# A change to a kernel

A Trainium2 kernel in raw Bass. Each change is traced through the code before it is run; then its result is given, and at the end why.

## The inputs

From the reference program:

~~~python
kernel_name = 'mk_conv_preact_d4_conv_nhwc128_r2_e324a9'
~~~

The reference program's inputs, by name, type and shape:

~~~text
x: float32 [1, 256, 256, 64]
L0_conv_mask: float32 [1, 256, 256]
L0_conv_norm_w: float32 [64]
L0_conv_norm_b: float32 [64]
L0_conv_w_left: float32 [64, 64]
L0_conv_w_right: float32 [64, 64]
L0_conv_w_lgate: float32 [64, 64]
L0_conv_w_rgate: float32 [64, 64]
L0_conv_w_ogate: float32 [64, 64]
L0_conv_onorm_w: float32 [64]
L0_conv_onorm_b: float32 [64]
L0_conv_w_out: float32 [64, 64]
L1_conv_norm_a: float32 [64]
L1_conv_norm_b: float32 [64]
L1_conv_Wl: float32 [64, 64]
L1_conv_bl: float32 [64]
L1_conv_Wr: float32 [64, 64]
L1_conv_br: float32 [64]
L1_conv_Wlg: float32 [64, 64]
L1_conv_blg: float32 [64]
L1_conv_Wrg: float32 [64, 64]
L1_conv_brg: float32 [64]
L1_conv_Wog: float32 [64, 64]
L1_conv_bog: float32 [64]
L1_conv_on_a: float32 [64]
L1_conv_on_b: float32 [64]
L1_conv_Wo: float32 [64, 64]
L1_conv_bo: float32 [64]
L2_conv_mask: float32 [1, 256, 256]
L2_conv_w_a_p: float32 [64, 64]
L2_conv_b_a_p: float32 [64]
L2_conv_w_a_g: float32 [64, 64]
L2_conv_b_a_g: float32 [64]
L2_conv_w_b_p: float32 [64, 64]
L2_conv_b_b_p: float32 [64]
L2_conv_w_b_g: float32 [64, 64]
L2_conv_b_b_g: float32 [64]
L2_conv_w_g: float32 [64, 64]
L2_conv_b_g: float32 [64]
L2_conv_w_z: float32 [64, 64]
L2_conv_b_z: float32 [64]
L2_conv_ln_in_scale: float32 [64]
L2_conv_ln_in_bias: float32 [64]
L2_conv_ln_out_scale: float32 [64]
L2_conv_ln_out_bias: float32 [64]
L3_conv_ln_in_g: float32 [64]
L3_conv_ln_in_b: float32 [64]
L3_conv_ln_out_g: float32 [64]
L3_conv_ln_out_b: float32 [64]
L3_conv_Wl: float32 [64, 64]
L3_conv_bl: float32 [64]
L3_conv_Wr: float32 [64, 64]
L3_conv_br: float32 [64]
L3_conv_Wo: float32 [64, 64]
L3_conv_bo: float32 [64]
L3_conv_Wlg: float32 [64, 64]
L3_conv_blg: float32 [64]
L3_conv_Wrg: float32 [64, 64]
L3_conv_brg: float32 [64]
L3_conv_Wog: float32 [64, 64]
L3_conv_bog: float32 [64]
~~~

## The kernel

This version passes the check below. Parts that the changes do not touch are left out, as marked.

~~~python
from contextlib import ExitStack
import concourse.bass as bass
from concourse import mybir
F32 = mybir.dt.float32
BF16 = mybir.dt.bfloat16
F16 = mybir.dt.float16
ALU = mybir.AluOpType
ACT = mybir.ActivationFunctionType
P = 128
N = 256
C = 64
HALF = 32
NT = N // P
BLK = 16
COLS = 2048
NCH = N * N // 2 // COLS
# ... lines 17 to 23 left out
LAYERS = [
# ... lines 25 to 29 left out
K_CENTER, K_MEAN, K_GROUP, K_IDENT, K_DROP, K_LAST, K_SIDE, K_CENTER_OUT, K_END = \
# ... lines 31 to 49 left out
def build(nc, x_in, masks, consts, params, out):
    ctx = ExitStack()
    with ctx:
        def sb(name, shape, dt=F32):
            return ctx.enter_context(nc.sbuf_tensor(name, shape, dt))
# ... lines 55 to 64 left out
        LR = sb("LR", [P, NT, C, N])
# ... lines 66 to 68 left out
        class Arena:
            def __init__(self, at=0):
                self.at = at
            def take(self, cols):
                v = flat[:, self.at:self.at + cols]
                self.at += cols
                assert self.at <= NT * C * N
                return v
        kept0 = sb("kept0", [P, HALF * N])
        obuf = [kept0[:, i * 16 * 256:(i + 1) * 16 * 256] for i in range(2)]
        xh_b = [[obuf[h // 2][:, at:at + COLS // 2].bitcast(F16) for at in (h % 2 * COLS, h % 2 * COLS + COLS // 2)]
                for h in range(4)]
        squares = [sb(f"squares{i}", [P, 4 * N]) for i in range(2)]
        rings = [[sb(f"{name}s", [P, 2 * BANK])[:, :], square[:, :]] for name, square in zip(("sig", "msg"), squares)]
        sig, msg = ([v[:, i * 256:(i + 1) * 256].rearrange("p (c m) -> p c m", c=C) for v in ring for i in range(4)]
                    for ring in rings)
        sum1 = sb("sum1", [P, NT, 2 * N])
        sum2 = sb("sum2", [P, NT, 2 * N])
# ... lines 87 to 94 stand in the diff
        small = sb("small", [P, 16])
        stats = sb("stats", [P, 4 * NCH, 6])
# ... lines 97 to 99 left out
        ones1 = sb("ones1", [1, P])
        eps1 = sb("eps1", [P, 1])
        epso = sb("epso", [P, 1])
        epsx = sb("epsx", [P, 1])
# ... lines 104 to 111 left out
        prep = sem("prep")
# ... lines 113 to 135 left out
        summed = sem("summed")
        sums_cleared = sem("sums_cleared")
        turned = sem("turned")
# ... lines 139 to 142 left out
        gate_ready = sem("gate_ready")
        tokens_ready = sem("tokens_ready")
        mean_off = sem("mean_off")
        gated_ready = sem("gated_ready")
        x_ready = sem("x_ready")
        stats_taken = sem("stats_taken")
        summed_up = sem("summed_up")
        moment = sem("moment")
# ... lines 151 to 154 left out
        def advance(*counts):
            for sem_, n in counts:
                sem_.n += n
        K = lambda c, rows=P: kst[0:rows, c:c + P]
        def vector_of(number):
            return lambda i, rows=P: prms[number % 2][0:rows, W_VEC + i:W_VEC + i + 1]
        def load_parameters(sp, number):
            sp.dma_start(prms[number % 2][:, :], params[number]).then_inc(prep.s, 16)
            if LAYERS[number]["masked"]:
                sp.dma_start(mask_sb[:, :, :], masks[number // 2]).then_inc(prep.s, 16)
        with nc.Block() as block:
            @block.sync
            def _(sp):
                for s in sems:
                    sp.sem_inc(s.s, CREDIT)
                sp.dma_start(kst[:, :], consts).then_inc(prep.s, 16)
                load_parameters(sp, 0)
                sp.wait_ge(prep.s, prep.n + 48)
# ... lines 173 to 178 left out
        def unrolled(steps, *stages):
            for k in range(steps + max(lag for _, lag in stages)):
                for run, lag in stages:
                    if 0 <= k - lag < steps:
                        run(k - lag)
# ... lines 184 to 219 left out
        def load_xh_chunk(sp, n, h, k_is_b):
            for s in range(2):
# ... lines 222 to 227 stand in the diff
            wfold, blast, wout_w = (rings[0][0][:, a:a + n] for a, n in ((0, 320), (320, P), (448, P)))
            wfold, blast = wfold[0:C, :], blast[0:C, :]
# ... lines 230 to 232 left out
            def project_pe(pe):
                pe.wait_ge(folded.s, folded.n + (3 if late else 2))
                pe.matmul(projected_w, K(K_DROP, C), wfold, start=True, stop=False)
                pe.matmul(projected_w, blast, w_cat, start=False, stop=False)
                pe.matmul(projected_w, K(K_LAST, 1), prm[0:1, W_BIAS:W_BIAS + 320],
                          start=False, stop=True).then_inc(weights.s, 1)
                if late:
                    pe.matmul(centered_w, K(K_CENTER_OUT), wout_w, start=True, stop=True)
                    pe.matmul(biased_w, w_out, vec(V_OB), start=True, stop=True).then_inc(late_folded.s, 1)
            def turn_pe(pe):
                pe.wait_ge(weights.s, weights.n + 4)
                pe.transpose(most_row, most, K(K_IDENT)).then_inc(weights.s, 1)
# ... lines 245 to 250 left out
            def start(dve):
                dve.tensor_scalar(wfold, w_cat, vec(V_NW, C), None, ALU.mult).then_inc(folded.s, 1)
                dve.tensor_scalar(blast, K(K_LAST, C), vec(V_NB, C), None, ALU.mult).then_inc(folded.s, 1)
                if late:
                    dve.tensor_scalar(wout_w, w_out, vec(V_OW), None, ALU.mult).then_inc(folded.s, 1)
# ... lines 256 to 261 left out
            def row(dve):
                if late:
                    dve.wait_ge(late_folded.s, late_folded.n + 1)
                    dve.tensor_copy(wout_c[:, :], centered_w).then_inc(late_folded.s, 1)
                    dve.tensor_tensor(bias_c, biased_w, vec(V_BO), ALU.add).then_inc(late_folded.s, 1)
                dve.wait_ge(weights.s, weights.n + 5)
                dve.reduce_max(small[0:1, 9:10], most_row, mybir.AxisListType.X).then_inc(weights.s, 1)
            def rest(dve):
# ... lines 270 to 275 left out
                dve.tensor_scalar(most, scale, X_SCALE, None, ALU.mult).then_inc(weights.s, 1)
                dve.tensor_scalar(wproj, wproj, scale, None, ALU.mult).then_inc(weights.s, 1)
                dve.wait_ge(weights.s, weights.n + 11)
                dve.reciprocal(unscale, most).then_inc(weights.s, 1)
                dve.tensor_copy(whigh[:, :], wproj).then_inc(weights.s, 1)
                dve.wait_ge(weights.s, weights.n + 13)
                dve.tensor_tensor(wlow[:, :], wproj, whigh[:, :], ALU.subtract).then_inc(weights.s, 1)
                dve.wait_ge(weights.s, weights.n + 14)
                for part, w in enumerate((whigh, wlow)):
                    dve.tensor_tensor(wog[part][:, :].rearrange("p (h s) -> p h s" if late else "p (s h) -> p h s", s=2),
                                      w[:, 256:320].unsqueeze(2).broadcast_to([P, C, 2]),
                                      kst[:, K_SIDE:K_SIDE + 2].unsqueeze(1).broadcast_to([P, C, 2]),
                                      ALU.mult).then_inc(weights.s, 1)
            return project_pe, turn_pe, spread_pe, on_act, start, copy, greatest, row, rest
        def advance_fold(number):
            advance((weights, 16), (folded, 2))
            if not LAYERS[number]["gate_first"]:
                advance((folded, 1), (late_folded, 3))
# ... lines 294 to 298 left out
        def load_x(sp, h, n=None):
# ... lines 300 to 302 left out
        fold_project, fold_turn, fold_spread, fold_act, fold_start, fold_copy, fold_greatest, fold_row, fold_rest = fold(0)
# ... lines 304 to 324 left out
        with nc.Block() as block:
# ... lines 326 to 367 left out
            def _(dve):
# ... lines 369 to 376 left out
                def count(i, k):
# ... lines 378 to 383 left out
        def prepare(number, layer):
# ... lines 385 to 388 left out
            with nc.Block() as block:
                @block.tensor
                def _(pe):
                    pe.wait_ge(step.s, step.n + 1)
                    pe.matmul(bank(0)[:, 0:1], K(K_GROUP), mean, start=True, stop=True).then_inc(step.s, 1)
                    pe.wait_ge(step.s, step.n + 4)
                    pe.matmul(bank(1)[:, 0:1], K(K_GROUP), second, start=True, stop=True).then_inc(step.s, 1)
                    pe.wait_ge(step.s, step.n + 8)
                    pe.matmul(bank(2)[:, 0:1], K(K_CENTER), b, start=True, stop=True).then_inc(step.s, 1)
# ... lines 398 to 405 left out
                def _(dve):
                    if from_sums:
# ... lines 408 to 412 left out
                        dve.tensor_scalar(mean, total, 1.0 / TOKENS, None, ALU.mult).then_inc(step.s, 1)
                        dve.tensor_scalar(dev, total, 1.0 / TOKENS, shift, ALU.mult, ALU.add).then_inc(summed_up.s, 1)
                        dve.wait_ge(summed_up.s, summed_up.n + 3)
                        dve.scalar_tensor_tensor(second, dev, -1.0, dev, ALU.mult, ALU.mult).then_inc(summed_up.s, 1)
# ... lines 417 to 423 left out
                    dve.tensor_tensor(dev, mean, bank(0)[:, 0:1], ALU.subtract).then_inc(step.s, 1)
                    dve.wait_ge(step.s, step.n + 3)
                    dve.scalar_tensor_tensor(second, dev, dev, var, ALU.mult, ALU.add).then_inc(step.s, 1)
                    dve.wait_ge(step.s, step.n + 7)
                    dve.tensor_scalar(b, bank(0)[:, 0:1], a, -1.0, ALU.mult, ALU.mult).then_inc(step.s, 1)
                    dve.tensor_scalar(cen[:, :], K(K_CENTER), a, None, ALU.mult).then_inc(step.s, 1)
# ... lines 430 to 435 left out
        def norm(block, number, layer):
            ar = Arena(6 * COLS)
            xa = xt_chunks
            high, low = ([ar.take(COLS // 2).bitcast(F16), v[:, :, :].rearrange("p t n -> p (t n)").bitcast(F16)]
# ... lines 440 to 442 left out
            per, tiles = 64 if k_is_b else 32, 2 * NCH
# ... lines 444 to 492 left out
            def _(act):
# ... lines 494 to 497 left out
                def root(t):
                    act.wait_ge(variance.s, variance.n + t + 1)
                    act.wait_ge(rooted.s, rooted.n + t - 1)
                    act.activation(lnv[t % 2], banks[3][:, :], ACT.Ln, bias=epsx[:, :],
                                   scale=1.0 / X_SCALE ** 2).then_inc(logged.s, 1)
                    act.wait_ge(logged.s, logged.n + t + 1)
                    act.wait_ge(normed.s, normed.n + t - 3)
                    act.activation(rs[t % 4], lnv[t % 2], ACT.Exp, scale=-0.5).then_inc(rooted.s, 1)
# ... lines 506 to 513 left out
            def _(pool):
                for h in range(4):
                    pool.wait_ge(stored[h].s, stored[h].n)
                for h in range(2):
                    pool.memset(high[h][96:P, :], X_SCALE).then_inc(rows_set.s, 1)
                    pool.memset(low[h][96:P, :], 0.0).then_inc(rows_set.s, 1)
            @block.vector
            def _(dve):
                def scale(t):
                    dve.wait_ge(rooted.s, rooted.n + t + 1)
                    dve.wait_ge(lows_ready.s, lows_ready.n + t - 3)
                    dve.scalar_tensor_tensor(yc[t % 4][0:kept, :], banks[t % 3][0:kept, :], cb[0:kept, :],
                                             rs[t % 4][0:kept, :], ALU.add, ALU.mult).then_inc(normed.s, 1)
                def halve(t):
# ... lines 528 to 531 left out
                    dve.tensor_copy(high[h][0:kept, cols], yc[t % 4][0:kept, :]).then_inc(highs_ready.s, 1)
                    dve.wait_ge(highs_ready.s, highs_ready.n + t + 1)
                    dve.tensor_tensor(low[h][0:kept, cols], yc[t % 4][0:kept, :], high[h][0:kept, cols],
                                      ALU.subtract).then_inc(lows_ready.s, 1)
                dve.wait_ge(rows_set.s, rows_set.n + 4)
                for t in range(tiles + 1):
                    if t < tiles:
# ... lines 539 to 541 left out
            advance((loaded[0], 16 * NCH), (loaded[1], 16 * NCH), (stored[0], per * NCH // 2), (stored[1], per * NCH // 2),
                    (centered, 2 * NCH), (variance, 2 * NCH), (squared, 2 * NCH), (logged, 2 * NCH),
                    (rooted, 2 * NCH), (normed, 2 * NCH), (rows_set, 4), (highs_ready, 2 * NCH),
# ... lines 545 to 550 stand in the diff
            def where(n, g):
                if k_is_b:
# ... lines 553 to 555 left out
            def _(sp):
                if half == 1:
                    sp.wait_ge(stored[1].s, stored[1].n)
                    sp.wait_ge(summed.s, summed.n)
# ... lines 560 to 593 left out
            def _(act):
                if half == 0:
                    act.preload_act_table_set("sigmoid_and_others")
                with act.Fori(0, NCH // 4) as i:
                    for h in range(4):
                        for g in range(8):
                            group = 32 * i + 8 * h + g
                            act.wait_ge(projected.s, projected.n + group + 1)
                            if half == 1 and g >= 4:
                                act.wait_ge(summed.s, summed.n)
# ... lines 604 to 611 left out
            if masked:
                @block.gpsimd
                def _(pool):
                    with pool.Fori(0, NCH // 4) as i:
                        for h in range(4):
                            for g in by_pool:
# ... lines 618 to 620 left out
                                if half == 1 and g >= 4:
                                    pool.wait_ge(summed.s, summed.n)
                                pool.wait_ge(products_ready.s, products_ready.n + group - 7)
                                pool.tensor_tensor(msg[g], sig[g],
                                                   mask_sb[:, kt, bass.ds(m, 4)].unsqueeze(1).broadcast_to([P, C, 4]),
                                                   ALU.mult).then_inc(gates_masked.s, 1)
            @block.vector
            def _(dve):
# ... lines 629 to 631 left out
                with dve.Fori(0, NCH // 4) as i:
                    for h in range(4):
                        for g in range(8):
                            group = 32 * i + 8 * h + g
                            kt, m = where(4 * i + h, g)
                            if masked and g + 1 in by_vector:
# ... lines 638 to 640 left out
                                dve.tensor_tensor(msg[g + 1], sig[g + 1],
                                                  mask_sb[:, kt_v, bass.ds(m_v, 4)].unsqueeze(1).broadcast_to([P, C, 4]),
                                                  ALU.mult).then_inc(gate_masked_v.s, 1)
# ... lines 644 to 649 left out
                            dve.scalar_tensor_tensor(dest[:, kt, :, bass.ds(m, 4)],
                                                     bank(g).rearrange("p (m c) -> p c m", m=4)[:, 0:C, :],
                                                     unscale, gate[g], ALU.mult, ALU.mult) \
                                .then_inc(products_ready.s, 1)
            advance(*((landed[h], 8 * NCH) for h in range(4)), (projected, 8 * NCH), (gates_ready, 8 * NCH),
                    (products_ready, 8 * NCH))
            if masked:
                advance((gates_masked, 6 * NCH), (gate_masked_v, 2 * NCH))
        slot = lambda c: flat[:, c * COLS:(c + 1) * COLS]
        def halves(c):
            return [slot(c)[:, part * COLS // 2:(part + 1) * COLS // 2].bitcast(F16) for part in range(2)]
        def quarters(c):
            return [slot(c)[:, i * BANK:(i + 1) * BANK] for i in range(4)]
        class Homes:
            def __init__(self, number):
                layer = LAYERS[number]
# ... lines 666 to 677 stand in the diff
                self.gated = None if gate_first else quarters(15)
        def kept(ut, low):
            v = kept0[:, :] if ut == 0 else flat[:, 8 * COLS:10 * COLS] if low else flat[:, 0:HALF * N]
            return (v.bitcast(BF16)[:, 0:HALF * N] if low else v).rearrange("p (c j) -> p c j", j=N)
# ... lines 682 to 685 left out
        def load_os(sp, layer, homes, c):
            ut, vb = at(c)
            sp.dma_start(homes.os[c % 4].rearrange("p (s f) -> p s f", s=2),
                         (OSL if layer["low"] else OS)[ut, vb::8, :, :, :].rearrange("s p q f -> p s (q f)")) \
                .then_inc(landed[c % 4].s, 16)
        def load_xh(sp, layer, homes, c):
            ut, vb = at(c)
            for part in range(2):
                buf = homes.xh[c % len(homes.xh)][part]
# ... lines 695 to 700 left out
        def load_xt(sp, homes, c):
            sp.dma_start(homes.xt[c % len(homes.xt)], pair_chunk(XT, *at(c))).then_inc(loaded_xt[c % 4].s, 16)
        def contract(block, number, layer):
            low = layer["low"]
            src = LRb if low else LR
            off_a, off_b = (0, HALF) if layer["left_a"] else (HALF, 0)
# ... lines 707 to 717 stand in the diff
                        ch = 16 * cq + 4 * g + c
                        for kt in range(NT):
                            last = pe.matmul(banks[e % 3][:, c * N:(c + 1) * N],
                                             src[:, kt, off_a + ch, ut * P:(ut + 1) * P],
                                             src[:, kt, off_b + ch, :], start=kt == 0, stop=kt == NT - 1)
                    last.then_inc(contracted.s, 1)
# ... lines 724 to 729 stand in the diff
                    act.wait_ge(contracted.s, contracted.n + e + 1)
                    act.activation(by_channel[piece % 2][:, 4 * g:4 * g + 4, :, :],
# ... lines 732 to 734 left out
                    if e >= 2:
                        act.wait_ge(summed.s, summed.n + 4 * (e - 1))
# ... lines 737 to 740 left out
            def _(dve):
                dve.wait_ge(stored[1].s, stored[1].n)
# ... lines 743 to 750 stand in the diff
                        if e or two:
                            dve.wait_ge(summed.s, summed.n + 4 * e + 2 * two - 1)
                        dve.tensor_tensor(sum1[:, ut, :].rearrange("p (c v r) -> p c v r", c=2, r=16),
                                          sum1[:, ut, :].rearrange("p (c v r) -> p c v r", c=2, r=16),
                                          by_channel[piece % 2][:, 4 * g + 2 * two:4 * g + 2 * two + 2, :, :],
                                          ALU.add).then_inc(summed.s, 1)
                        if two == 0:
                            dve.wait_ge(squares_ready.s, squares_ready.n + e + 1)
                        if e or two:
                            dve.wait_ge(summed.s, summed.n + 4 * e + 2 * two)
                        dve.tensor_tensor(sum2[:, ut, :], sum2[:, ut, :],
                                          squares[e % 2][:, 2 * two * N:2 * (two + 1) * N],
# ... lines 763 to 768 stand in the diff
                        sp.wait_ge(stored[0].s, stored[0].n + 32)
                        sp.wait_ge(summed.s, summed.n + 4 * 4 * 3)
# ... lines 771 to 773 left out
                    sp.dma_start((OSL if low else OS)[ut, :, :, cq, :].rearrange("v p f -> p v f"),
                                 hold[piece % 2].rearrange("p (v f) -> p v f", v=16)) \
                        .then_inc(stored[piece % 2].s, 16)
# ... lines 777 to 802 stand in the diff
                        for kt in range(NT):
                            last = pe.matmul(banks[e % 3][:, c * N:(c + 1) * N],
                                             src[:, kt, off_a + 4 * g + c, ut * P:(ut + 1) * P],
                                             src[:, kt, off_b + 4 * g + c, :], start=kt == 0, stop=kt == NT - 1)
                    last.then_inc(contracted.s, 1)
            @block.scalar
# ... lines 809 to 817 stand in the diff
                                   ACT.Copy).then_inc(copied.s, 1)
                    act.wait_ge(copied.s, copied.n + e + 1)
                    if e >= 2:
                        act.wait_ge(summed.s, summed.n + 4 * (e - 1))
                    act.activation(squares[e % 2][:, :].rearrange("p (c j) -> p c j", c=4),
                                   keep[ut][:, 4 * g:4 * g + 4, :], ACT.Square).then_inc(squares_ready.s, 1)
# ... lines 824 to 846 stand in the diff
                        if two == 0:
                            dve.wait_ge(copied.s, copied.n + e + 1)
                        if e or two:
                            dve.wait_ge(summed.s, summed.n + 4 * e + 2 * two - 1)
                        dve.tensor_tensor(sum1[:, ut, :].rearrange("p (c j) -> p c j", c=2),
                                          sum1[:, ut, :].rearrange("p (c j) -> p c j", c=2),
                                          keep[ut][:, 4 * g + 2 * two:4 * g + 2 * two + 2, :],
                                          ALU.add).then_inc(summed.s, 1)
                        if two == 0:
                            dve.wait_ge(squares_ready.s, squares_ready.n + e + 1)
                        if e or two:
                            dve.wait_ge(summed.s, summed.n + 4 * e + 2 * two)
                        dve.tensor_tensor(sum2[:, ut, :], sum2[:, ut, :],
                                          squares[e % 2][:, 2 * two * N:2 * (two + 1) * N],
# ... lines 861 to 868 stand in the diff
                load_os(sp, layer, homes, 0)
                load_os(sp, layer, homes, 1)
                load_xh(sp, layer, homes, 0)
                load_xt(sp, homes, 0)
                if low:
                    load_os(sp, layer, homes, 2)
                    load_os(sp, layer, homes, 3)
                    load_xt(sp, homes, 1)
                else:
                    sp.wait_ge(contracted.s, contracted.n + 12)
                    load_xh(sp, layer, homes, 1)
                    load_xt(sp, homes, 1)
                    sp.wait_ge(contracted.s, contracted.n + 14)
                    load_os(sp, layer, homes, 2)
                    load_os(sp, layer, homes, 3)
                    if len(homes.xt) > 2:
                        load_xt(sp, homes, 2)
                sp.wait_ge(contracted.s, contracted.n + 16)
                for c in range(1 if low else 2, len(homes.xh)):
# ... lines 888 to 897 stand in the diff
            dve.tensor_tensor(s1, s1, t1, ALU.add).then_inc(moment.s, 1)
            dve.tensor_tensor(s2, s2, sum2[:, ut, N:2 * N], ALU.add).then_inc(moment.s, 1)
            dve.wait_ge(moment.s, n + 1)
            dve.tensor_scalar(s1, s1, 1.0 / C, None, ALU.mult).then_inc(moment.s, 1)
            dve.wait_ge(moment.s, n + 3)
            dve.tensor_tensor(t1, s1, s1, ALU.mult).then_inc(moment.s, 1)
            dve.wait_ge(moment.s, n + 4)
# ... lines 905 to 916 stand in the diff
            v = t[:, ut, 0:N].rearrange("p (s v) -> p s v", s=2)[:, :, 16 * vb:16 * vb + 16]
            return v.unsqueeze(2).broadcast_to([P, 2, channels, 16])
        def wide(v):
            return v.rearrange("p (s c v) -> p s c v", s=2, v=16)
# ... lines 921 to 927 stand in the diff
                              kept(ut, layer["low"]).rearrange("p c (s j) -> p s c j", s=2)[:, :, :, 16 * vb:16 * vb + 16],
                              token(by, c, HALF), op).then_inc(done.s, 1)
        def finish(block, number, layer):
            low, gate_first, end, homes = layer["low"], layer["gate_first"], number == len(LAYERS) - 1, Homes(number)
            k_is_b = layer["k_is_b"]
            xi, xh, nrm, nat = homes.xt, homes.xh, homes.nrm, homes.nat
            ring0, og = ([v[:, c * BANK:(c + 1) * BANK] for v in ring for c in range(2)] for ring in rings)
            aff, gated = (None, ring0) if gate_first else (ring0, homes.gated)
            n_t = [o.rearrange("p (w v) -> p w v", v=16) for o in nrm]
            turn_bank = (lambda t: bank((6, 7, 0, 1)[t % 4])) if gate_first else (lambda t: bank(6 + t % 2))
            consumed = mean_off if gate_first else normalized
            vec, wog, unscale, bias_c = vector_of(number), wogs[number % 2], unscales[number % 2], bias_cs[number % 2]
            w_out = prms[number % 2][:, W_OUT:W_OUT + P] if gate_first else wout_cs[number % 2][:, :]
            out_nat = out.rearrange("o (t a) (s v) c -> t (o a) s (v c)", t=NT, s=2)
# ... lines 942 to 948 stand in the diff
                return v.rearrange("p (g j r) -> p g j r", g=8, j=4)
            @block.sync
            def _(sp):
                def store(c):
                    ut, vb = at(c)
                    if end:
# ... lines 955 to 957 left out
                    else:
                        sp.wait_ge(x_ready.s, x_ready.n + 4 * c + 4)
                        sp.dma_start(pair_chunk(XT, ut, vb), x_of(c)).then_inc(stored[c % 4].s, 16)
                for c in range(NCH + 2):
                    if c + 4 < NCH:
                        sp.wait_ge(consumed.s, consumed.n + 2 * c + 2)
                        load_os(sp, layer, homes, c + 4)
                    if c < NCH and c + len(xh) < NCH:
                        sp.wait_ge(gate_projected.s, gate_projected.n + 4 * c + 4)
                        load_xh(sp, layer, homes, c + len(xh))
                    if end and 1 <= c <= NCH:
                        if c - 1 + len(xi) < NCH:
                            sp.wait_ge(x_ready.s, x_ready.n + 4 * c)
# ... lines 971 to 979 left out
                if not end:
                    for h in range(4):
                        sp.wait_ge(stored[h].s, stored[h].n + 48)
                    sp.wait_ge(turned.s, turned.n + tiles - 4)
                    for h in range(2):
                        load_xt_chunk(sp, h, h, LAYERS[number + 1]["k_is_b"])
                store(NCH - 1)
                if end:
# ... lines 988 to 990 left out
            def _(pe):
                def turn(t):
                    c, q = divmod(t, 4)
                    if q == 0:
                        pe.wait_ge(normalized.s, normalized.n + (c + 1 if gate_first else 2 * c + 2))
                    if t == 2:
                        pe.wait_ge(copied.s, copied.n)
                    if gate_first:
                        pe.wait_ge(gated_ready.s, gated_ready.n + t - 3)
                    else:
# ... lines 1001 to 1007 stand in the diff
                    if q == 0:
                        pe.wait_ge(loaded_xh[c % 4].s, loaded_xh[c % 4].n + 32 * (c // 4) + 32)
                    pe.wait_ge(gate_ready.s, gate_ready.n + t - 1)
                    for w, part in ((0, 0), (0, 1), (1, 0)):
                        x = xh[c % len(xh)][part]
# ... lines 1013 to 1015 left out
                def project_out(t):
                    pe.wait_ge(fed.s, fed.n + t + 1)
                    pe.wait_ge(taken.s, taken.n + t - 1)
                    pe.matmul(bank(4 + t % 2), w_out, (gated if gate_first else aff)[t % 4],
                              start=True, stop=True).then_inc(out_projected.s, 1)
                def turn_back(t):
                    pe.wait_ge(x_ready.s, x_ready.n + t + 1)
                    pe.wait_ge(tokens_ready.s, tokens_ready.n + t - 1)
                    for j in range(4):
                        last = pe.transpose(bank(t % 2)[:, j * P:(j + 1) * P],
                                            homes.xo[:, (4 * (t % 4) + j) * P:(4 * (t % 4) + j + 1) * P], K(K_IDENT))
# ... lines 1027 to 1032 left out
            def _(act):
                def scale_shift(t):
                    act.wait_ge(turned.s, turned.n + t + 1)
# ... lines 1036 to 1041 left out
                def sigmoid(t):
                    act.wait_ge(gate_projected.s, gate_projected.n + t + 1)
                    act.wait_ge(gated_ready.s, gated_ready.n + t - 3)
                    act.activation(og[t % 4], bank(2 + t % 2), ACT.Sigmoid, scale=unscale).then_inc(gate_ready.s, 1)
                def back(t):
# ... lines 1047 to 1050 left out
                    act.activation(nat[c % 2].rearrange("p (s v c) -> p v s c", s=2, c=C)[:, 4 * q:4 * q + 4, :, :],
                                   bank(t % 2).rearrange("p (j c s) -> p j s c", j=4, s=2),
                                   ACT.Copy).then_inc(tokens_ready.s, 1)
                def square(t):
                    c, q = divmod(t, 4)
                    act.wait_ge(x_ready.s, x_ready.n + t + 1)
                    act.wait_ge(stats_taken.s, stats_taken.n + t)
                    act.activation(sum1[:, 0, N:2 * N].bitcast(BF16).rearrange("p (g f) -> p g f", f=64),
                                   pair_cols(x_of(c), q), ACT.Square, bias=shift,
                                   accum_out=stats[:, t, 1:2]).then_inc(stats_taken.s, 1)
# ... lines 1061 to 1067 stand in the diff
                act.preload_act_table_set("sigmoid_and_others")
                if not end:
                    act.wait_ge(weights.s, weights.n)
                unrolled(tiles, (second_root, 0), (scale_shift, 0), (sigmoid, 0), *([(square, SL)] if gate_first else []),
                         *([(back, TBA)] if end else []))
            @block.gpsimd
# ... lines 1074 to 1081 stand in the diff
                    if q == 0:
                        pool.wait_ge(loaded_xt[c % 4].s, loaded_xt[c % 4].n + 16 * (c // 4) + 16)
                    if end:
                        pool.wait_ge(turned_back.s, turned_back.n + t - 3)
                    pool.wait_ge(gated_ready.s, gated_ready.n + t + 1)
# ... lines 1087 to 1105 stand in the diff
                def gate(t):
                    dve.wait_ge(scaled.s, scaled.n + t + 1)
                    dve.wait_ge(gate_ready.s, gate_ready.n + t + 1)
                    dve.wait_ge(out_projected.s, out_projected.n + t - 3)
                    dve.tensor_tensor(gated[t % 4], turn_bank(t), og[t % 4], ALU.mult).then_inc(gated_ready.s, 1)
                def add(t):
# ... lines 1112 to 1115 left out
                    dve.scalar_tensor_tensor(pair_cols(x_of(c), q), tall(bank(4 + t % 2)), vec(V_BO),
                                             pair_cols(x_of(c), q), ALU.add, ALU.add,
                                             accum_out=stats[:, t, 0:1]).then_inc(x_ready.s, 1)
                def gate_late(t):
                    dve.wait_ge(out_projected.s, out_projected.n + t + 1)
                    dve.wait_ge(gate_ready.s, gate_ready.n + t + 1)
                    dve.wait_ge(x_ready.s, x_ready.n + t - 3)
                    dve.scalar_tensor_tensor(gated[t % 4], bank(4 + t % 2), bias_c, og[t % 4],
                                             ALU.add, ALU.mult).then_inc(gated_ready.s, 1)
                def count(t):
# ... lines 1126 to 1145 stand in the diff
            if end:
                advance((turned_back, 4 * NCH), (tokens_ready, 4 * NCH))
            else:
                advance((stats_taken, 4 * NCH))
        for number, layer in enumerate(LAYERS):
# ... lines 1151 to 1228 left out
~~~

## The check

Each version is built for the chip and then run in the instruction-level simulator with its race detector on. The run must end, and the outputs must be finite and agree with the reference within bounds. A version can fail by a data race, a semaphore race, a deadlock, NaN or inf, wrong values, a read of memory that it has not written, or a refusal by the build. The simulator fills memory that was never written with NaN and refuses most reads of bytes that still belong to an earlier tile.

## Change 1, to the kernel above

~~~diff
--- before.py
+++ after.py
@@ -87,8 +87,7 @@
         mask_sb = sb("mask_sb", [P, NT, N])
         kst = sb("kst", [P, K_END])
         prms = [sb(f"prm{i}", [P, W_END]) for i in range(2)]
-        whigh = sb("whigh", [P, 320], F16)
-        wlow = sb("wlow", [P, 320], F16)
+        halves_of_w = [[sb(f"w{name}{i}", [P, 320], F16) for name in ("high", "low")] for i in range(2)]
         wogs = [[sb(f"wog{i}{part}", [P, P], F16) for part in range(2)] for i in range(2)]
         cen = sb("cen", [P, P])
         wout_cs = [sb(f"wout_c{i}", [P, P]) for i in range(2)]
@@ -222,6 +221,7 @@
                 sp.dma_start(xh_cols(xh_b[h][s], k_is_b), xh_rows(n, s, k_is_b)).then_inc(landed[h].s, 16)
         def fold(number):
             prm, vec, wog, unscale = prms[number % 2], vector_of(number), wogs[number % 2], unscales[number % 2]
+            whigh, wlow = halves_of_w[number % 2]
             wout_c, bias_c, late = wout_cs[number % 2], bias_cs[number % 2], not LAYERS[number]["gate_first"]
             w_cat, w_out = prm[0:C, W_CAT:W_CAT + 320], prm[:, W_OUT:W_OUT + P]
             most, scale = small[:, 8:9], small[:, 10:11]
@@ -545,6 +545,7 @@
                     (lows_ready, 2 * NCH))
         def project(block, number, layer, half):
             k_is_b, masked = layer["k_is_b"], layer["masked"]
+            whigh, wlow = halves_of_w[number % 2]
             dest = LRb if layer["low"] else LR
             gate, unscale = msg if masked else sig, unscales[number % 2]
             by_vector, by_pool = (1, 5), (0, 2, 3, 4, 6, 7)
@@ -666,12 +667,11 @@
                 low, end, gate_first = layer["low"], number == len(LAYERS) - 1, layer["gate_first"]
                 if low:
                     self.os = [slot(10).bitcast(BF16)[:, i * 1024:(i + 1) * 1024] for i in range(4)]
-                    nrm, xh, xt = (11, 12), (13, 0, 1, 2), (14, 15, 3, 6)
+                    nrm, xh, xt = (11, 12, 7), (13, 0, 1, 2), (14, 15, 3, 6)
                 else:
                     self.os = [slot(c)[:, i * 1024:(i + 1) * 1024] for c in (4, 10) for i in range(2)]
-                    nrm = (5, 6)
-                    xh, xt = ((8, 9, 11, 15), (12, 13, 14, 7)) if gate_first else \
-                        ((8, 9), (12, 13)) if end else ((8, 9, 11), (12, 13, 14, 7))
+                    nrm = (5, 6, 15) if gate_first else (5, 6)
+                    xh, xt = ((8, 9), (12, 13)) if end else ((8, 9, 11), (12, 13, 14, 7))
                 self.nrm, self.xh, self.xt = [slot(c) for c in nrm], [halves(c) for c in xh], [slot(c) for c in xt]
                 self.nat = [slot(14), slot(7)] if end else None
                 self.xo = slot(11) if end else None
@@ -707,11 +707,21 @@
             hold = [(o[:, :].bitcast(BF16)[:, 0:16 * 256] if low else o[:, :]) for o in obuf]
             by_channel = [o.rearrange("p (v c r) -> p c v r", v=16, c=16) for o in hold]
             parts = [(piece, g) for piece in range(4) for g in range(4)]
+            more = number + 1 < len(LAYERS)
+            if more:
+                fold_project, fold_turn, fold_spread, fold_act, fold_start, fold_copy, fold_greatest, fold_row, fold_rest = \
+                    fold(number + 1)
             @block.tensor
             def _(pe):
                 pe.wait_ge(products_ready.s, products_ready.n)
                 for e, (piece, g) in enumerate(parts):
                     ut, cq = divmod(piece, 2)
+                    if more and e == 4:
+                        fold_project(pe)
+                    if more and e == 7:
+                        fold_turn(pe)
+                    if more and e == 9:
+                        fold_spread(pe)
                     if e >= 3:
                         pe.wait_ge(copied.s, copied.n + e - 2)
                     for c in range(4):
@@ -724,6 +734,8 @@
             @block.scalar
             def _(act):
                 for e, (piece, g) in enumerate(parts):
+                    if more and e == 6:
+                        fold_act(act)
                     if piece >= 2 and g == 0:
                         act.wait_ge(stored[piece % 2].s, stored[piece % 2].n + 16)
                         act.wait_ge(summed.s, summed.n + 4 * 4 * (piece - 1))
@@ -743,8 +755,20 @@
                 dve.memset(sum1[:, :, :], 0.0).then_inc(sums_cleared.s, 1)
                 dve.memset(sum2[:, :, :], 0.0).then_inc(sums_cleared.s, 1)
                 dve.wait_ge(sums_cleared.s, sums_cleared.n + 2)
+                if more:
+                    dve.wait_ge(prep.s, prep.n + (32 if LAYERS[number + 1]["masked"] else 16))
                 for e, (piece, g) in enumerate(parts):
                     ut = piece // 2
+                    if more and e == 1:
+                        fold_start(dve)
+                    if more and e == 4:
+                        fold_copy(dve)
+                    if more and e == 6:
+                        fold_greatest(dve)
+                    if more and e == 8:
+                        fold_row(dve)
+                    if more and e == 10:
+                        fold_rest(dve)
                     for two in range(2):
                         if two == 0:
                             dve.wait_ge(copied.s, copied.n + e + 1)
@@ -763,6 +787,8 @@
                                           ALU.add).then_inc(summed.s, 1)
             @block.sync
             def _(sp):
+                if more:
+                    load_parameters(sp, number + 1)
                 for piece in range(4):
                     ut, cq = divmod(piece, 2)
                     if piece == 3:
@@ -777,26 +803,19 @@
                 sp.wait_ge(stored[0].s, stored[0].n + 32)
             advance((contracted, 16), (copied, 16), (squares_ready, 16), (summed, 64), (stored[0], 32), (stored[1], 32),
                     (sums_cleared, 2))
+            if more:
+                advance((prep, 32 if LAYERS[number + 1]["masked"] else 16))
+                advance_fold(number + 1)
         def contract_kept(block, number, layer):
             low, homes = layer["low"], Homes(number)
             src = LRb if low else LR
             off_a, off_b = (0, HALF) if layer["left_a"] else (HALF, 0)
             keep = [kept(ut, low) for ut in range(2)]
             parts = [(ut, g) for ut in range(2) for g in range(8)]
-            more = number + 1 < len(LAYERS)
-            if more:
-                fold_project, fold_turn, fold_spread, fold_act, fold_start, fold_copy, fold_greatest, fold_row, fold_rest = \
-                    fold(number + 1)
             @block.tensor
             def _(pe):
                 pe.wait_ge(products_ready.s, products_ready.n)
                 for e, (ut, g) in enumerate(parts):
-                    if more and e == 4:
-                        fold_project(pe)
-                    if more and e == 7:
-                        fold_turn(pe)
-                    if more and e == 9:
-                        fold_spread(pe)
                     if e >= 3:
                         pe.wait_ge(copied.s, copied.n + e - 2)
                     for c in range(4):
@@ -809,9 +828,7 @@
             def _(act):
                 act.preload_act_table_set("natural_log_exp_and_others")
                 for e, (ut, g) in enumerate(parts):
-                    if more and e == 6:
-                        fold_act(act)
-                    if e == 12:
+                    if e == 11:
                         root(act, 0)
                     act.wait_ge(contracted.s, contracted.n + (e + 1 if ut == 0 or low else e // 2 * 2 + 2))
                     act.activation(keep[ut][:, 4 * g:4 * g + 4, :], banks[e % 3][:, :].rearrange("p (c j) -> p c j", c=4),
@@ -824,23 +841,11 @@
             @block.vector
             def _(dve):
                 dve.memset(epso[:, :], EPS * layer["div"] ** 2)
-                if more:
-                    dve.wait_ge(prep.s, prep.n + (32 if LAYERS[number + 1]["masked"] else 16))
                 for e, (ut, g) in enumerate(parts):
-                    if more and e == 1:
-                        fold_start(dve)
-                    if more and e == 4:
-                        fold_copy(dve)
-                    if more and e == 6:
-                        fold_greatest(dve)
-                    if more and e == 8:
-                        fold_row(dve)
-                    if more and e == 10:
-                        fold_rest(dve)
                     if e == 9:
                         dve.wait_ge(summed.s, summed.n + 36)
                         moments(dve, 0)
-                    if e == 13:
+                    if e == 12:
                         dve.wait_ge(moment.s, moment.n + (3 if layer["gate_first"] else 8))
                         normalize_chunk(dve, layer, homes, 0)
                     for two in range(2):
@@ -861,8 +866,6 @@
                                           ALU.add).then_inc(summed.s, 1)
             @block.sync
             def _(sp):
-                if more:
-                    load_parameters(sp, number + 1)
                 for h in range(2):
                     sp.wait_ge(stored[h].s, stored[h].n)
                 sp.wait_ge(contracted.s, contracted.n + 10)
@@ -888,10 +891,23 @@
                     load_xh(sp, layer, homes, c)
                 for c in range(2 if low else 3, len(homes.xt)):
                     load_xt(sp, homes, c)
-            if more:
-                advance((prep, 32 if LAYERS[number + 1]["masked"] else 16))
-                advance_fold(number + 1)
             advance((contracted, 16), (copied, 16), (squares_ready, 16), (summed, 64))
+        def moments_on_gpsimd(pool):
+            s1, t1, s2 = sum1[:, 1, 0:N], sum1[:, 1, N:2 * N], sum2[:, 1, 0:N]
+            n = moment.n + 8
+            pool.wait_ge(summed.s, summed.n)
+            pool.tensor_tensor(s1, s1, t1, ALU.add).then_inc(moment.s, 1)
+            pool.tensor_tensor(s2, s2, sum2[:, 1, N:2 * N], ALU.add).then_inc(moment.s, 1)
+            pool.wait_ge(moment.s, n + 1)
+            pool.tensor_scalar(s1, s1, 1.0 / C, None, ALU.mult).then_inc(moment.s, 1)
+            pool.wait_ge(moment.s, n + 2)
+            pool.tensor_scalar(s2, s2, 1.0 / C, None, ALU.mult).then_inc(moment.s, 1)
+            pool.wait_ge(moment.s, n + 3)
+            pool.tensor_tensor(t1, s1, s1, ALU.mult).then_inc(moment.s, 1)
+            pool.wait_ge(moment.s, n + 5)
+            pool.tensor_tensor(s2, s2, t1, ALU.subtract).then_inc(moment.s, 1)
+            pool.wait_ge(moment.s, n + 6)
+            pool.tensor_scalar(s2, s2, 0.0, None, ALU.max).then_inc(moment.s, 1)
         def moments(dve, ut):
             s1, t1, s2 = sum1[:, ut, 0:N], sum1[:, ut, N:2 * N], sum2[:, ut, 0:N]
             n = moment.n + 8 * ut
@@ -905,12 +921,12 @@
             dve.scalar_tensor_tensor(s2, s2, 1.0 / C, t1, ALU.mult, ALU.subtract).then_inc(moment.s, 1)
             dve.wait_ge(moment.s, n + 5)
             dve.tensor_scalar(s2, s2, 0.0, None, ALU.max).then_inc(moment.s, 1)
-        def root(act, ut):
+        def root(act, ut, made=6):
             s2, log = sum2[:, ut, 0:N], sum2[:, ut, N:2 * N]
             n = moment.n + 8 * ut
-            act.wait_ge(moment.s, n + 6)
+            act.wait_ge(moment.s, n + made)
             act.activation(log, s2, ACT.Ln, bias=epso[:, :]).then_inc(moment.s, 1)
-            act.wait_ge(moment.s, n + 7)
+            act.wait_ge(moment.s, n + made + 1)
             act.activation(s2, log, ACT.Exp, scale=-0.5).then_inc(moment.s, 1)
         def token(t, c, channels):
             ut, vb = at(c)
@@ -921,7 +937,7 @@
         def normalize_chunk(dve, layer, homes, c):
             ut, vb = at(c)
             by, op, done = (sum1, ALU.subtract, mean_off) if layer["gate_first"] else (sum2, ALU.mult, normalized)
-            to = wide(homes.nrm[c % 2])
+            to = wide(homes.nrm[c % len(homes.nrm)])
             dve.wait_ge(landed[c % 4].s, landed[c % 4].n + 16 * (c // 4) + 16)
             dve.tensor_tensor(to[:, :, 0:HALF, :], wide(homes.os[c % 4]), token(by, c, HALF), op).then_inc(done.s, 1)
             dve.tensor_tensor(to[:, :, HALF:C, :],
@@ -942,7 +958,7 @@
             fed, taken = (gated_ready, x_ready) if gate_first else (scaled, gated_ready)
             SL = 7
             PO, GL, AL, CL, TB, TBA = (3, 7, 9, 0, 0, 0) if gate_first else (2, 6, 0, 8, 5, 4)
-            tiles, SECOND = 4 * NCH, 10
+            tiles, SECOND, MOMENTS, AHEAD = 4 * NCH, 22, 9, 4 if gate_first else 0
             def x_of(c):
                 return homes.xo if end else xi[c % len(xi)]
             def by_token(v):
@@ -1001,7 +1017,7 @@
                         pe.wait_ge(scaled.s, scaled.n + t - 1)
                     for j in range(4):
                         last = pe.transpose(by_token(turn_bank(t))[:, :, j, :],
-                                            n_t[c % 2][:, :, 4 * q + j], K(K_IDENT))
+                                            n_t[c % len(nrm)][:, :, 4 * q + j], K(K_IDENT))
                     last.then_inc(turned.s, 1)
                 def out_gate(t):
                     c, q = divmod(t, 4)
@@ -1061,7 +1077,7 @@
                 def second_root(t):
                     if t == SECOND:
                         act.preload_act_table_set("natural_log_exp_and_others")
-                        root(act, 1)
+                        root(act, 1, MOMENTS - 2)
                         act.preload_act_table_set("sigmoid_and_others")
                     if t == 2:
                         act.wait_ge(summed.s, summed.n)
@@ -1074,8 +1090,8 @@
             def _(pool):
                 def normalize(c):
                     pool.wait_ge(mean_off.s, mean_off.n + 2 * c + 2)
-                    pool.wait_ge(moment.s, moment.n + (8 if c < 8 else 16))
-                    v = wide(nrm[c % 2])
+                    pool.wait_ge(moment.s, moment.n + (8 if c < 8 else 8 + MOMENTS))
+                    v = wide(nrm[c % len(nrm)])
                     pool.tensor_tensor(v, v, token(sum2, c, C), ALU.mult).then_inc(normalized.s, 1)
                 def add(t):
                     c, q = divmod(t, 4)
@@ -1087,19 +1103,23 @@
                     pool.tensor_tensor(by_b(x_of(c), q) if end else by_token_cols(x_of(c), q),
                                        by_token(gated[t % 4]), by_token_cols(xi[c % len(xi)], q),
                                        ALU.add).then_inc(x_ready.s, 1)
+                def second_moments(k):
+                    if k == (3 if gate_first else 6):
+                        moments_on_gpsimd(pool)
                 if gate_first:
-                    unrolled(NCH, (normalize, 0))
+                    unrolled(NCH, (second_moments, 0), (normalize, 0))
                 else:
-                    unrolled(tiles, (add, 0))
+                    unrolled(tiles, (second_moments, 0), (add, 0))
             @block.vector
             def _(dve):
                 def normalize(t):
-                    c = t // 4
-                    if t % 4 or t == 0:
+                    c = (t + AHEAD) // 4
+                    if t % 4 or not 0 < c < NCH:
                         return
-                    dve.wait_ge(turned.s, turned.n + t - 4)
-                    if not gate_first or c >= 8:
-                        dve.wait_ge(moment.s, moment.n + (8 if c < 8 else 16))
+                    if c >= len(nrm):
+                        dve.wait_ge(turned.s, turned.n + 4 * (c - len(nrm)) + 4)
+                    if c >= 8:
+                        dve.wait_ge(moment.s, moment.n + 8 + MOMENTS)
                     if gate_first:
                         dve.wait_ge(normalized.s, normalized.n + c)
                     normalize_chunk(dve, layer, homes, c)
@@ -1126,20 +1146,17 @@
                     c, q = divmod(t, 4)
                     dve.wait_ge(x_ready.s, x_ready.n + t + 1)
                     dve.bn_stats(stats[:, t, :], pair_cols(x_of(c), q)).then_inc(stats_taken.s, 1)
-                def second_moments(t):
-                    if t == SECOND:
-                        moments(dve, 1)
                 dve.wait_ge(summed.s, summed.n)
                 if gate_first:
-                    unrolled(tiles, (second_moments, 0), (normalize, 0), (gate, GL), (add, AL))
+                    unrolled(tiles, (normalize, 0), (gate, GL), (add, AL))
                 elif end:
-                    unrolled(tiles, (second_moments, 0), (normalize, 0), (gate_late, GL))
+                    unrolled(tiles, (normalize, 0), (gate_late, GL))
                 else:
-                    unrolled(tiles, (second_moments, 0), (normalize, 0), (gate_late, GL), (count, CL))
+                    unrolled(tiles, (normalize, 0), (gate_late, GL), (count, CL))
             for h in range(4):
                 advance((landed[h], 4 * NCH), (loaded_xh[h], 8 * NCH), (loaded_xt[h], 4 * NCH), (stored[h], 4 * NCH))
             advance((turned, 4 * NCH), (gate_projected, 4 * NCH), (out_projected, 4 * NCH), (scaled, 4 * NCH),
-                    (gate_ready, 4 * NCH), (gated_ready, 4 * NCH), (x_ready, 4 * NCH), (moment, 16),
+                    (gate_ready, 4 * NCH), (gated_ready, 4 * NCH), (x_ready, 4 * NCH), (moment, 8 + MOMENTS),
                     (normalized, NCH if gate_first else 2 * NCH))
             if gate_first:
                 advance((mean_off, 2 * NCH))
~~~

### Trace

1. The hunks in order.
- `whigh`, `wlow` become `halves_of_w[number % 2]`, four F16 tiles of 320 columns (1280 more bytes per partition).
- `fold` and `project` pick the pair by parity.
- `Homes`: low layers get `nrm` (11, 12, 7). Full gate_first layers get `nrm` (5, 6, 15) and `xh` drops slot 15.
- `contract` gains the fold of layer number+1 and its loads; `contract_kept` loses them along with the advances.
- `root(act, 0)` moves from e=12 to 11, `normalize_chunk(…, 0)` from e=13 to 12.
- `moments_on_gpsimd` replaces the DVE moments of ut=1; `root` takes `made`; `MOMENTS` is 9, `SECOND` 22, `AHEAD` 4 or 0.
- `nrm` is indexed modulo `len(nrm)` on DVE, Pool and PE, and the DVE waits are rewritten.

2. Fold in `contract`, slot cycle. DVE e=1 runs `fold_start`, raising `folded`. PE at e=4 waits for it, having issued tiles 0 to 3, which need only `copied` 1. DVE e=4 runs `fold_copy`; PE e=7 turns; DVE e=8 does `row`; PE e=9 spreads; DVE e=10 does `rest`. ACT at e=6 has needed `summed` 16, that is DVE e=3. ACT at e=8 also waits `stored[0]+16` and `summed` 16, which need the first piece's store and DVE e=3. SP issues the parameter loads first and they wait on nothing. No cycle appears.

3. Does the fold disturb `project` half 1, which now runs after it? `wogs`, `unscales`, `wout_cs`, `prms` and now `halves_of_w` are split by parity. `wfold`, `blast` and `wout_w` lie in `rings[0][0]`, which ACT overwrites as `sig` in half 1. ACT ends `contract` at e=15 behind `act.wait_ge(summed.s, summed.n + 4 * (e - 1))`, 56, so DVE has finished e=13, after `fold_rest` at e=10. `rest` itself waits `weights.n + 14` before `wog`, so the scratch reads are over. `mask_sb` is single: a masked layer followed by a masked one would have it rewritten before half 1 reads it. The list of layers is left out, so this rests unresolved. `advance_fold` moves with its block, so bases agree.

4. Moments on Pool. Increments: s1 add, s2 add, s1 scale, s2 scale, t1, subtract, max: seven. Waits: n+1 before s1 scale, n+2 before s2 scale, n+3 before t1, n+5 before subtract, n+6 before max. Each names the true producer. `root(act, 1, MOMENTS - 2)` waits n+7, then n+8 and ends at n+9. The advance is 8+9=17, and readers wait `8 + MOMENTS`. Operands are all SBUF, as the Trainium skill requires of GpSimd, and the cross-instruction dependencies have semaphore waits. `pool.wait_ge(summed.s, summed.n)` follows all sums.

5. Can Pool's increments mix with the first eight? `root(act, 0)` at ACT e=11 stands before the Squares of e=11 to 15, whose `squares_ready` feeds the last `summed`. ScalarE is strict FIFO by the Trainium skill, and Pool waits that last `summed`. In gate_first, `normalize(0..2)` also wait `moment.n + 8` before k=3. Closed.

6. Earlier `normalize_chunk(0)` at e=12. In a full layer it writes slot 5, which is kt 0 of channels 40 to 47, last read for ut=1 by g=3, e=11. At e=12 DVE has passed `copied` 12, whose ACT op for e=11 waited `contracted` 12. The reads are over. Its os input needs only `contracted` 10, when slot 4 (channels 32 to 39) is free. `root` at ACT e=11 needs moments at DVE e=9, which need `summed` 36, available from ACT e=8. Closed.

7. Loop with `AHEAD` 4, gate_first. t=0 gives c=1, t=4 gives c=2, t=8 gives c=3 with wait `turned` 4; t=28 gives c=8 with wait `moment` 17; t=56 gives c=15 with wait `turned` 52. `second_root` at ACT t=22 needs roughly `gated_ready` 19, met by DVE at k=25, and `square(15)`, met by `add(15)` at k=24; both precede t=28. No deadlock. For the other layers c=2 waits `turned` 4, as `t - 4` gave.

8. New slots. Low slot 7 first takes c=2 in `finish`, after `dve.wait_ge(summed.s, summed.n)`, so the LRb reads are done; no other low home names 7. Slot 15 in the full gate_first layer also starts at c=2 in `finish`. `xh` with three buffers reloads by `c + len(xh)` behind `gate_projected`. Closed.

9. Who else assumed two `nrm` buffers? The unchanged SP tail of `finish` reads `sp.wait_ge(turned.s, turned.n + tiles - 4)`, then `load_xt_chunk(sp, h, h, …)` for h = 0, 1. The value is 60: chunks 0 to 14 turned, chunk 15 (tiles 60 to 63) not. With two buffers chunk 14 was the last in `nrm[0]`, slot 5, and chunk 15 was in slot 6. The wait fits a destination that overlaps slot 5. `xt_chunks` is defined in a left-out line, but `Arena(6 * COLS)` in `norm`, beside `xa = xt_chunks`, starts after slots 0 to 5, and the low homes skip 4 and 5 alone once slot 7 is taken. In a full layer slot 4 holds os 0 and 1, finished by chunk 13. Slots 4 and 5 therefore fit every printed wait.

10. The same with three buffers: 13 % 3 = 1 (slot 6), 14 % 3 = 2 (slot 15), 15 % 3 = 0 (slot 5). Chunk 15 now sits in slot 5, and PE reads it in `turn(60)` to `turn(63)` through `n_t[c % len(nrm)]`. Does something else hold SP until `turn(63)`? The final `store(NCH - 1)` and its `x_ready` 64 come after the loads. An earlier store, at most chunk 14, waits `x_ready` 60. That rests on `project_out(59)`, which has lag 3 and runs at k=62, so `turn(62)` precedes it, while `turn(63)` is at k=63. `stored + 48` concerns chunks up to 11. Nothing printed orders `turn(63)` before the DMA into slot 5. Low layers keep chunk 15 in slot 11, and other full layers keep two buffers, so only the full gate_first layer is exposed; the old three-way `xh` choice indicates that one exists.

11. Space: 1280 bytes of growth; `kst` and `prms` widths are left out, so no total can be formed.

12. Ranking. The likeliest fault is the prefetch for the next layer into slot 5 unordered with the last turn of chunk 15, because the wait of 60 was right for two buffers only. The unseen position of `xt_chunks` and the layer list leave room for a pass; the mask reload would also be a race. Forecast: a data race on SBUF between SP's DMA and the transposes of chunk 15.

Verdict before the run: it fails with a data race (chance of passing: 27 in 100).

### Result

The version failed with a data race.

~~~text
RaceCondition: Single-core race (core 0)
WRITE(LR) without proper synchronization with prior op READ(LR) which is PE instruction #6157, but this WRITE is only synchronized with PE instructions through #6156. The current op is SDMA packets on HWDGE queue of SP (qSPDynamicHW) engines 0,1,2,3,4,5,6,7,8,9,10,11,12,13,14,15 (#479 on engine 0).
Prior Instruction I-12385 :  PE Matmult wait:S[gated_ready]>=188 out=[dt.float32@bank0_set+512:[[1024, 128], [64, 8], [1, 16]]] in=[dt.float32@kst_set+384:[[898, 128], [1, 128]], dt.float32@LR_set+10252:[[32768, 128], [16, 128]]] start_tensor_calc=True stop_tensor_calc=True is_transpose=True tile_size=(128, 128) tile_position=(0, 0) 
Current Instruction I-11596 :  SP DMACopy out=[dt.float32@LR_set+10240:[[32768, 128], [256, 4], [1, 256]]] in=[dt.float32@XT_set+256:[[2048, 128], [262144, 4], [1, 256]]] queue=qSPDynamicHW mode=Copy oob_is_err=True cce_op=AluOpType.bypass single_packet=False ant_dge_precooked=True  update:S[loaded1]+=16
  F
~~~

## Trying a fix

Step 10 found it: DMACopy I-11596 (`loaded1`) writes slot 5 at LR_set+10240, while PE #6157, reading LR_set+10252, is the first transpose of `turn(63)`. SP is ordered only through #6156. With chunk 15 left in slot 5, a repair must make SP wait for all `tiles` turns.

~~~diff
--- before.py
+++ after.py
@@ -997,5 +997,5 @@
                     for h in range(4):
                         sp.wait_ge(stored[h].s, stored[h].n + 48)
-                    sp.wait_ge(turned.s, turned.n + tiles - 4)
+                    sp.wait_ge(turned.s, turned.n + tiles)
                     for h in range(2):
                         load_xt_chunk(sp, h, h, LAYERS[number + 1]["k_is_b"])
~~~

The count of 64 is reached only by the last transpose of `turn(63)`, so every read of slots 4 and 5 by the turns precedes both loads. No deadlock is expected: all loads that chunk 15 needs are issued earlier, and its turns do not need `store(15)`. The left-out layer list leaves a risk, since a later layer may still show a mask reload race or a race on another moved slot. Chance of passing: 76 in 100.

The patched version passed the check.

The run confirms that the race is gone and that the later wait does not deadlock; the patched version was not run on a chip. It cures the fault but over-orders: the wait also holds the loads in layers whose chunk 15 is not in slot 5. It holds the load for h = 0 as well, whose destination is set in a left-out line; if that lies outside slot 5, it did not need the later count either. So "must make SP wait for all `tiles` turns" is needed only for the load into slot 5 under chunk 15.

## Why change 1 failed

The deciding rule is stated by the message: a DMA that overwrites a buffer needs a wait behind its last reader when that reader is an instruction of an engine other than the DMA's issuer. In the kernel before the change `nrm` was `(5, 6)`: slot 5 ended with chunk 14, which the count of 60 covers.

A chip could be harmed (not run): the Trainium skill's big-picture page calls unsynchronised access to the same memory a real hazard, and an early DMA would spoil the transpose input.

The trace in hindsight. The forecast was right; steps 9 and 10 decided it.

Step 7 is false in "`square(15)`, met by `add(15)` at k=24": before `second_root` at k=22, ACT has run `square(14)`, met by `add(14)` at k=23, and `sigmoid(21)`, needing `gated_ready` 18, not 19. Step 9's "skip 4 and 5 alone" is false: the low homes also skip 8 and 9, which `kept` takes.

Steps 9 and 10 inferred the place of `xt_chunks`, whose definition is left out, from printed lines; the message settles slot 5. Step 3's mask doubt stands in lines the patched version keeps, so the check did not object there.

To carry over. When a rotating buffer gains a slot, recompute which slot holds the last chunk, and test each hard-coded tail wait such as `tiles - 4` against every prefetch that reuses that slot.
